# A change to a kernel

A Trainium2 kernel in raw Bass. Each change is traced through the code before it is run; then its result is given, and at the end why.

## The inputs

The reference program's inputs, by name, type and shape:

~~~text
L0_attn_x: float32 [8, 512, 128]
L0_attn_W_qkv: float32 [128, 384]
L0_ffn_gate_weight: float32 [32, 128]
L0_ffn_e_score_correction_bias: float32 [32]
L0_ffn_experts_gate_up: float32 [32, 128, 128]
L0_ffn_experts_down: float32 [32, 128, 64]
L0_ffn_shared_gate_w: float32 [128, 128]
L0_ffn_shared_up_w: float32 [128, 128]
L0_ffn_shared_down_w: float32 [128, 128]
L1_attn_q_w: float32 [128, 128]
L1_attn_q_b: float32 [128]
L1_attn_k_w: float32 [128, 128]
L1_attn_k_b: float32 [128]
L1_attn_v_w: float32 [128, 128]
L1_attn_v_b: float32 [128]
L1_attn_o_w: float32 [128, 128]
L1_attn_o_b: float32 [128]
L1_attn_qn_scale: float32 [128]
L1_attn_kn_scale: float32 [128]
L1_ffn_w_gate: int32 [384, 128]
L1_ffn_w_up: int32 [384, 128]
L1_ffn_w_down: int32 [128, 384]
~~~

## The kernel

This version passes the check below. Parts that the changes do not touch are left out, as marked.

~~~python
import math
from contextlib import ExitStack
import concourse.bass as bass
from concourse import mybir
F32 = mybir.dt.float32
F32R = mybir.dt.float32r
BF16 = mybir.dt.bfloat16
U32 = mybir.dt.uint32
I32 = mybir.dt.int32
ALU = mybir.AluOpType
ACT = mybir.ActivationFunctionType
AX = mybir.AxisListType
P = 128
NB = 8
T = 512
NT = T // P
H = 16
HD = P // H
HG = 4
NG = H // HG
CT = P // HG
PER_O = 2
NO = NG // PER_O
SLOT = CT // PER_O
PARTS = 3
PAIRS = 6
# ... lines 27 to 32 stand in the diff
NE = NG * NT
E = 32
EI = 64
NPAIR = E // 2
FF = NPAIR + 1
TOPG, TOPK, NGRP = 4, 6, 8
ROUTE_SCALE = 2.5
# ... lines 40 to 44 left out
WEIGHT_SCALE = 1.0 / 127.0
S1_N = H * NT
FB = 3
LATE = 8
HH = H // 2
V_AT, Q_AT, K_AT = 16, 24, 34
MT_AT = (48, 11)
OT_AT = (46, 9)
STATS_AT, NORM_AT = 16, 21
# ... lines 54 to 64 stand in the diff
TURNS = [t for n in range(S1_N) for t in [g for g, at in GUEST_AT.items() if at == n] + [n]]
BANK = {t: i % FB for i, t in enumerate(TURNS)}
def exists(turn, b):
    if not isinstance(b, int):
        return True
    if isinstance(turn, int):
# ... lines 71 to 77 left out
def turn_before(turn, b):
    order = TURNS[:TURNS.index(turn)]
    for back in range(2):
# ... lines 81 to 83 left out
        order = TURNS
# ... lines 85 to 94 left out
def layernorm_buffers(ctx, nc, name):
    def sb(n, shape):
        return ctx.enter_context(nc.sbuf_tensor(f"{name}_{n}", shape, F32))
    def sem(n):
        return ctx.enter_context(nc.semaphore(f"{name}_{n}"))
# ... lines 100 to 109 left out
def layernorm_apply(nc, dve, g, ln, b, y):
    X = g["X"]
    dve.wait_ge(ln["pool"], 2 * b + 2)
    for k in range(NT):
        ins = nc.vector.tensor_scalar(X[:, b, k, :], y[:, k, :], ln["mv"][:, k, 0:1], ln["rstd"][:, k:k + 1],
                                      ALU.subtract, ALU.mult)
    ins.then_inc(ln["x_done"], 1)
def layernorm_apply_pool(nc, pool, g, ln, b, y, first=False):
# ... lines 118 to 139 left out
def divide_outputs(nc, att, n, o, rec, done):
    to, spread = outputs_of(att, n), [P, NT, HG, HD]
    for q in range(PER_O):
        ins = nc.vector.tensor_tensor(to[:, :, :, q, :], o[:, :, :, q, 0:HD],
# ... lines 144 to 149 left out
def write_pairs(sp, scratch, parts, n, done):
    dst = scratch.rearrange("r p t -> p r t")
    for k in range(2):
        src = parts[:, n, 0:2, :] if n == 0 else parts[:, n, 1 + k:2 + k, :].broadcast_to([P, 2, T])
        sp.dma_start(dst[:, 2 * k:2 * k + 2, :], src).then_inc(done, 16)
    sp.dma_start(dst[:, 4:6, :], parts[:, n, 0:3:2, :]).then_inc(done, 16)
def read_pairs(sp, scratch, dst, grp, done):
    for i in range(2):
        src = bass.AP(tensor=scratch.tensor, offset=(i * HH + 2 * grp) * T, ap=[[H * T, QKR], [1, 2 * T]])
        sp.dma_start(dst[HALF * i:HALF * i + QKR, 2 * grp:2 * grp + 2, :], src).then_inc(done, 16)
def split_in_parts(eng, ops, src, rest, parts, k, split, parts_done, zero=None):
# ... lines 161 to 183 left out
def attention0(outer, nc, g, x_t, w_qkv, load_more, more_in, e, m, wide):
    X, ident = g["X"], g["ident"]
    scratch = [[nc.dram_tensor(f"parts_{n}{i}", [PAIRS, P, T], BF16).ap() for i in range(2)] for n in "qk"]
    with ExitStack() as ctx:
        def sb(name, shape, dt=F32):
            return ctx.enter_context(nc.sbuf_tensor("a0_" + name, shape, dt))
        def sem(name):
            return outer.enter_context(nc.semaphore("a0_" + name))
# ... lines 192 to 200 left out
        qk, rest = (at_top(name, [P, 2, T], 2 * size + v_size * 4 + i * 2 * T * 4) for i, name in enumerate(("qk", "rest")))
        parts = e["parts0"]
        prob = sb("prob", [P, PSLOTS, UN, T])
        osb = [sb("osb0", [P, T]), e["dsb"]]
# ... lines 205 to 209 left out
        rec, att, ln = e["rec"], e["y"], e["ln0"]
        ps_s = ctx.enter_context(nc.psum_tensor("a0_ps_s", [P, 2, UN, T], F32))
        ps_f = ctx.enter_context(nc.psum_tensor("a0_ps_f", [P, FB, T], F32))
# ... lines 213 to 217 left out
        split, parts_done = sem("split"), sem("parts_done")
# ... lines 219 to 226 left out
        PARTS_C, OUT_C, MAX_C, MP_C = 2, 6 * 16, 2 * 16, 2
# ... lines 228 to 234 left out
        def _(sp):
# ... lines 236 to 241 left out
            def stack(b, p, grp, before=False):
                if before:
                    sp.wait_ge(s2_done, NU * (b - 2) + (grp + 1) * (NU // NG) + S2_C)
                for n, dst in ((0, qs), (1, ks)):
                    read_pairs(sp, scratch[n][p], dst[p], grp, stack_in[grp])
# ... lines 247 to 269 left out
            for i in range(2):
                for half in range(2):
                    src = bass.AP(tensor=g["fill"].tensor, offset=0, ap=[[0, PARTS], [1, HH * T]])
# ... lines 273 to 343 left out
        def _(pe):
# ... lines 345 to 359 left out
                nc.tensor.matmul(ps_f[:, BANK["qk"[n]], :], w[:, n, :], xt[p][:, :], start=True,
                                 stop=True).then_inc((q_done, k_done)[n], 1)
# ... lines 362 to 416 left out
            def s2(b, p, u):
                grp, kt, pair = u // (2 * NT), u // 2 % NT, u % 2
# ... lines 419 to 426 left out
            def pv(b, p, e):
                grp, kt = e // NT, e % NT
# ... lines 429 to 524 left out
        def _(pool):
# ... lines 526 to 528 left out
            def split_max(b, half_no):
                k = 2 * b + half_no
                src = nmax[:, half_no, :, :]
# ... lines 532 to 636 left out
                nc.vector.tensor_copy(m["xh"][:, b, :], self.ps_x).then_inc(m["x_hi"], 1)
                dve.wait_ge(m["x_hi"], b + 1)
                nc.vector.tensor_tensor(m["xl"][:, b, :], self.ps_x, m["xh"][:, b, :],
                                        ALU.subtract).then_inc(m["x_free"], 1)
# ... lines 641 to 653 left out
            nc.gpsimd.tensor_tensor(m["xh"][:, b, :], xt, self.g["zero"][:, :].broadcast_to([P, T]),
                                    ALU.add).then_inc(m["x_split"], 1)
            pool.wait_ge(m["x_split"], 2 * i + 1)
            nc.gpsimd.tensor_tensor(m["xl"][:, b, :], xt, m["xh"][:, b, :], ALU.subtract).then_inc(m["x_split"], 1)
# ... lines 658 to 670 left out
class FirstOutput:
    def __init__(self, nc, g, e, m, osb, rec, att, ln, ot_done, rec_done, att_done, sum_done):
        self.nc, self.g, self.e, self.m, self.osb, self.rec, self.att, self.ln = nc, g, e, m, osb, rec, att, ln
# ... lines 674 to 681 left out
    def tensor(self, pe, ps, j):
        nc, m = self.nc, self.m
        if j == 5:
            pe.wait_ge(self.ln["x_done"], NB)
            pe.wait_ge(self.att_done, NO * NB + 1)
# ... lines 687 to 693 left out
                mm = nc.tensor.matmul(ps[:, k * E:(k + 1) * E], self.e["xt0"][:, k * P:(k + 1) * P], m["gate"][:, :],
                                      start=True, stop=True)
# ... lines 696 to 704 left out
    def vector(self, dve, ps, j):
        nc, e, m, rec, att = self.nc, self.e, self.m, self.rec, self.att
        last = NO * NB - 1
        if j == 0:
# ... lines 709 to 711 left out
            nc.vector.reciprocal(rec[:, :, :, :], o[:, :, :, :, HD]).then_inc(self.rec_done, 1)
# ... lines 713 to 717 left out
        if j == 6:
            dve.wait_ge(m["x_turned"], NB)
            nc.vector.tensor_copy(e["xt0"][:, :], ps).then_inc(m["x_copied"], 1)
            nc.vector.tensor_copy(m["xh"][:, NB - 1, :], ps).then_inc(m["x_hi"], 1)
        if j == 7:
            dve.wait_ge(m["x_hi"], NB - len(X_POOL))
            nc.vector.tensor_tensor(m["xl"][:, NB - 1, :], ps, m["xh"][:, NB - 1, :],
                                    ALU.subtract).then_inc(m["x_free"], 1)
    def gpsimd(self, pool, j):
        if j == 1:
            pool.wait_ge(self.att_done, NO * NB + 1)
            self.nc.gpsimd.tensor_tensor(self.att[:, :, :], self.att[:, :, :], self.X, ALU.add).then_inc(self.sum_done, 1)
        if j == 3:
            layernorm_pool(self.nc, pool, self.g, self.ln, NB - 1)
            layernorm_apply_pool(self.nc, pool, self.g, self.ln, NB - 1, self.att, first=True)
def attention1_early(ctx, nc, first, wide):
    def sem(name):
        return ctx.enter_context(nc.semaphore("a1_" + name))
    e, place = {}, first
    for name, shape, dt in (("xb", [P, NT, P], F32), ("xr", [P, NT, P], F32), ("ms", [P, NT], F32), ("rr", [P, NT], F32),
                            ("xrh", [P, T], F32R), ("xrl", [P, T], F32R), ("turned", [P, 2, T], F32),
                            ("qk", [P, 2, T], F32), ("rest", [P, T], F32), ("parts", [P, 2, PARTS, T], BF16)):
        e[name] = nc.alloc_sbuf_tensor_at("a1_" + name, shape, dt, offset=place)
        place += -(-math.prod(shape[1:]) * (2 if dt == BF16 else 4) // 32) * 32
# ... lines 742 to 748 stand in the diff
    e["dsb"] = ctx.enter_context(nc.sbuf_tensor("moe_dsb", [P, T], F32))
    e["rec"] = ctx.enter_context(nc.sbuf_tensor("a0_rec", [P, NT, HG, PER_O], F32))
    e["ln0"] = layernorm_buffers(ctx, nc, "a0")
    e["y"] = ctx.enter_context(nc.sbuf_tensor("moe_y", [P, NT, P], F32))
    e["ln"] = layernorm_buffers(ctx, nc, "moe")
    e["scratch"] = [[nc.dram_tensor(f"parts1_{n}{i}", [PAIRS, P, T], BF16).ap() for i in range(2)] for n in "qk"]
    for name in ("w_scaled", "x_step", "x_pow", "xr_done", "xrh_done", "f_done", "f_taken", "rope_done", "split",
                 "parts_done", "parts_out"):
        e[name] = sem(name)
# ... lines 758 to 766 stand in the diff
        self.ct_taken = ct_taken
    def tensor(self, pe, k):
        nc, g, e = self.nc, self.g, self.e
        f_done, f_taken, dst = e["f_done"], e["f_taken"], self.ps_t
        if k == HEAD_TURN:
            pe.wait_ge(self.t_taken, self.t_free)
            pe.wait_ge(e["xr_done"], 1)
# ... lines 774 to 781 stand in the diff
            pe.wait_ge(f_taken, i + 1)
            nc.tensor.matmul(dst, e["wh"][:, i, :], e["xrh"][:, :], start=True, stop=False)
# ... lines 784 to 790 stand in the diff
    def scalar(self, act, k):
        nc, e = self.nc, self.e
        if k == HEAD_TURN + 1:
# ... lines 794 to 807 stand in the diff
        nc, e, c = self.nc, self.e, self.c
        turned = e["turned"]
# ... lines 810 to 835 stand in the diff
    def vector(self, dve, k):
        nc, e, x0 = self.nc, self.e, self.g["X"][:, 0, :, :]
        x_step = e["x_step"]
        if k == HEAD_RMS:
            nc.vector.tensor_tensor(e["xr"][:, :, :], x0, x0, ALU.mult).then_inc(x_step, 2)
        if k == HEAD_RMS + 1:
            dve.wait_ge(x_step, 2)
            nc.vector.tensor_reduce(e["ms"][:, :], e["xr"][:, :, :], AX.X, ALU.add).then_inc(x_step, 1)
            dve.wait_ge(x_step, 3)
            nc.vector.tensor_scalar(e["ms"][:, :], e["ms"][:, :], 1.0 / P, RMS_EPS, ALU.mult,
                                    ALU.add).then_inc(x_step, 1)
        if k == HEAD_SCALE:
            dve.wait_ge(e["x_pow"], 1)
            nc.vector.tensor_tensor(e["xr"][:, :, :], x0, e["rr"][:, :].unsqueeze(2).broadcast_to([P, NT, P]),
                                    ALU.mult).then_inc(e["xr_done"], 1)
    def weights(self, dve, j):
        nc, e, c = self.nc, self.e, self.c
# ... lines 853 to 866 stand in the diff
        if k == HEAD_POW:
            pool.wait_ge(e["x_step"], 4)
            nc.gpsimd.tensor_tensor(e["rr"][:, :], e["ms"][:, :], self.g["neg_half"][:, :],
                                    ALU.pow).then_inc(e["x_pow"], 1)
    def sync(self, sp):
        e = self.e
        parts_to_dram(sp, e, 0, 0)
        load_stacks(sp, e, (e["qs0"], e["ks0"]), 0, 0)
def parts_to_dram(sp, e, b, p):
    for n in range(2):
        sp.wait_ge(e["parts_done"], 2 * b + n + 1 + PARTS_C)
        write_pairs(sp, e["scratch"][n][p], e["parts"], n, e["parts_out"])
def load_stacks(sp, e, dsts, b, p):
    sp.wait_ge(e["parts_out"], OUT_C * (b + 1) + OUT_C)
# ... lines 881 to 883 left out
def attention1(ctx, nc, g, c, e, xh, xl, ff):
    X, ident = g["X"], g["ident"]
    with ExitStack() as inner:
        def sb(name, shape, dt=F32):
            return ctx.enter_context(nc.sbuf_tensor("a1_" + name, shape, dt))
        def sem(name):
            return ctx.enter_context(nc.semaphore("a1_" + name))
        w, bqk, norm_scale, vb, ob, cos, sin = (c[n] for n in ATT1_SHAPES)
        xb, xr, ms, rr, xrh, xrl, wh, wl, turned, qk, rest, parts = (
            e[n] for n in ("xb", "xr", "ms", "rr", "xrh", "xrl", "wh", "wl", "turned", "qk", "rest", "parts"))
        xn = xb
        att_t = sb("att_t", [P, T])
        xt = [e["xt0"], sb("xt1", [P, T])]
# ... lines 897 to 900 left out
        osb = sb("osb", [P, 2, T])
        rec = sb("rec", [P, NT, HG, PER_O])
        att = sb("att", [P, NT, P])
        ln = layernorm_buffers(ctx, nc, "a1")
        ps_s = inner.enter_context(nc.psum_tensor("a1_ps_s", [P, 2, UN, T], F32))
        ps_f = inner.enter_context(nc.psum_tensor("a1_ps_f", [P, 2, T], F32))
        ps_o = inner.enter_context(nc.psum_tensor("a1_ps_o", [P, T], F32))
        ps_t = inner.enter_context(nc.psum_tensor("a1_ps_t", [P, NT, P], F32))
        x_step, x_pow, xr_done, xrh_done, f_done, f_taken, rope_done, split, parts_done, parts_out, stack_in = (
# ... lines 910 to 921 left out
        def _(sp):
# ... lines 923 to 928 left out
            for src, ints, _, _ in ff["weights"]:
                sp.dma_start(ints[:, :, :], src).then_inc(ff["in"], 16)
# ... lines 931 to 936 left out
        def _(act):
            def take(dst, src, ready, value, done):
                act.wait_ge(ready, value)
                nc.scalar.activation(dst, src, ACT.Copy).then_inc(done, 1)
            def take_o(b, n):
                act.wait_ge(ot_done, NO * b + n - 1 + OT_C)
                take(osb[:, n, :], ps_o[:, :], pv_done, NE * b + PER_O * NT * (n + 1) + PV_C, o_taken)
            def units(b, p, u0, u1, qk_on, front, back, tail):
                for u in range(u0, u1):
                    if back:
# ... lines 947 to 949 left out
                        nc.scalar.activation(prob[:, u % PSLOTS, :, :], ps_s[:, u % 2, :, :], ACT.Sigmoid,
                                             scale=float(HD) ** -0.5).then_inc(exp_done, 1)
                    if u % 16 == 1 and (back if u > 16 else tail):
                        take_o(*((b, u // 16 - 1) if u > 16 else (b - 1, NO - 1)))
# ... lines 954 to 956 left out
            take_o(NB - 1, NO - 1)
            nc.scalar.activation(e["table"][:, :], g["zero"][:, :], ACT.Silu)
        @block.tensor
        def _(pe):
            pe.sem_inc(s2_done, S2_C)
            pe.sem_inc(pv_done, PV_C)
            pe.sem_inc(ot_done, OT_C)
            def v_product(b, p):
# ... lines 965 to 971 stand in the diff
                    pe.wait_ge(x_step, 4 * b + 1)
                elif k == 1:
                    pe.wait_ge(xr_done, b + 1)
                    if v_too:
                        pe.wait_ge(v_taken, b)
                if k >= 2:
                    pe.wait_ge(f_taken, FN * b + max(k - 1, 2))
                if k < 2:
                    src = (xb, xr)[k]
                    for kt in range(NT):
                        mm = nc.tensor.transpose(ps_f[:, k, kt * P:(kt + 1) * P], src[:, kt, :], g["ident"][:, :])
                else:
                    dst = ps_f[:, k % 2, :]
                    nc.tensor.matmul(dst, wh[:, k - 2, :], xrh[:, :], start=True, stop=False)
                    nc.tensor.matmul(dst, wl[:, k - 2, :], xrh[:, :], start=False, stop=False)
                    mm = nc.tensor.matmul(dst, wh[:, k - 2, :], xrl[:, :], start=False, stop=True)
                mm.then_inc(f_done, 1)
            def s2(b, p, u):
                grp, kt, pair = u // (2 * NT), u // 2 % NT, u % 2
# ... lines 991 to 998 left out
            def pv(b, p, e):
                grp, kt = e // NT, e % NT
                if e == 0:
                    pe.wait_ge(v_taken, b + 1)
                if e % (PER_O * NT) == 0:
                    pe.wait_ge(o_taken, NO * b + grp // PER_O + O_C)
# ... lines 1005 to 1010 left out
            def turn_o(b, n):
                pe.wait_ge(o_taken, NO * b + n + 1 + O_C)
                if n == 0:
                    pe.wait_ge(x_parted, b + XP_C)
                else:
                    pe.wait_ge(att_done, NO * b + n + ATT_C)
                for qt in range(NT):
                    mm = nc.tensor.transpose(ps_t[:, qt, :], osb[:, n, qt * P:(qt + 1) * P], ident[:, :])
                mm.then_inc(ot_done, 1)
            def turn_all(b):
                pe.wait_ge(att_done, NO * (b + 1) + ATT_C)
                for kt in range(NT):
                    mm = nc.tensor.transpose(ps_t[:, kt, :], att[:, kt, :], ident[:, :])
                mm.then_inc(at_done, 1)
# ... lines 1025 to 1031 stand in the diff
                pe.wait_ge(xn_done, b + 1)
                pe.wait_ge(y_taken, b + 1 + Y_C)
                for kt in range(NT):
                    mm = nc.tensor.transpose(ps_t[:, kt, :], xn[:, kt, :], ident[:, :])
                mm.then_inc(x_turned, 1)
            def units(b, p, u0, u1, qk_on, front, back, tail):
                for u in range(u0, u1):
                    if front and u == (V_FIRST_AT if is_first(b) else V1_AT):
# ... lines 1040 to 1061 left out
        def _(dve):
# ... lines 1063 to 1065 left out
            def rms(b):
# ... lines 1067 to 1071 left out
                nc.vector.tensor_tensor(xr[:, :, :], xb[:, :, :], xb[:, :, :], ALU.mult).then_inc(x_step, 1)
                dve.wait_ge(x_step, c + 2)
                nc.vector.tensor_reduce(ms[:, :], xr[:, :, :], AX.X, ALU.add).then_inc(x_step, 1)
                dve.wait_ge(x_step, c + 3)
                nc.vector.tensor_scalar(ms[:, :], ms[:, :], 1.0 / P, RMS_EPS, ALU.mult, ALU.add).then_inc(x_step, 1)
            def scale_x(b):
                dve.wait_ge(x_pow, b + 1)
                nc.vector.tensor_tensor(xr[:, :, :], xb[:, :, :],
                                        rr[:, :].unsqueeze(2).broadcast_to([P, NT, P]), ALU.mult).then_inc(xr_done, 1)
            def take_front(b, p, k):
                dve.wait_ge(f_done, FN * b + k + 1)
                if k == 0:
                    nc.vector.tensor_copy(xt[p][:, :], ps_f[:, k, :]).then_inc(f_taken, 1)
                    return
                if k == 1:
                    nc.vector.tensor_copy(xrh[:, :], ps_f[:, k, :]).then_inc(xrh_done, 1)
# ... lines 1088 to 1103 stand in the diff
                if isinstance(b, int) and b < 2:
                    dve.wait_ge(cleared, 2 * b + 2)
                dve.wait_ge(v_done, b + 1)
                nc.vector.tensor_tensor(v_tiles(va[p])[:, :, :, 0:HD],
                                        ps_f[:, 1, :].rearrange("p (k h d) -> p k h d", k=NT, h=H),
                                        vb[:, :].rearrange("p (h d) -> p h d", h=H).unsqueeze(1).broadcast_to(
                                            [P, NT, H, HD]), ALU.add).then_inc(v_taken, 1)
            def divide(b, n):
                o = output_parts(ps_t[:, :, :].rearrange("p k d -> p (k d)"))
                dve.wait_ge(ot_done, NO * b + n + 1 + OT_C)
                nc.vector.tensor_scalar_add(rec[:, :, :, :], o[:, :, :, :, HD], RENORM_EPS).then_inc(rec_done, 1)
                dve.wait_ge(rec_done, 2 * (NO * b + n) + 1)
                nc.vector.reciprocal(rec[:, :, :, :], rec[:, :, :, :]).then_inc(rec_done, 1)
                dve.wait_ge(rec_done, 2 * (NO * b + n) + 2)
                divide_outputs(nc, att, n, o, rec, att_done)
            def take_all(b):
                dve.wait_ge(at_done, b + 1)
                nc.vector.tensor_copy(att_t[:, :], ps_t[:, :, :]).then_inc(at_taken, 1)
            def add_x(b):
                dve.wait_ge(y_done, b + 1)
                nc.vector.tensor_tensor(att[:, :, :], ps_t[:, :, :],
                                        ob[:, :].unsqueeze(1).broadcast_to([P, NT, P]), ALU.add).then_inc(y_taken, 1)
                dve.wait_ge(y_taken, b + 1 + Y_C)
                nc.vector.tensor_tensor(att[:, :, :], att[:, :, :], X[:, b, :, :], ALU.add).then_inc(sum_done, 1)
# ... lines 1128 to 1134 left out
            def part_x(b):
                src = ps_t[:, :, :].rearrange("p k d -> p (k d)")
                dve.wait_ge(x_turned, b + 1)
                nc.vector.memset(ln["gate"][:, :], 0.0)
                nc.vector.tensor_copy(xh[:, b, :], src).then_inc(x_hi, 1)
                dve.wait_ge(x_hi, b + 1)
                nc.vector.tensor_tensor(xl[:, b, :], src, xh[:, b, :], ALU.subtract).then_inc(x_parted, 1)
            def units(b, p, u0, u1, qk_on, front, back, tail):
                for u in range(u0, u1):
# ... lines 1144 to 1153 left out
                    if back and is_last(b) and u in FFN_W_AT:
                        if u == FFN_W_AT[0]:
                            dve.wait_ge(ff["in"], 16 * len(ff["weights"]))
                            dve.wait_ge(rope_done, 2 * NB + R_C)
# ... lines 1158 to 1177 left out
        def _(pool):
            for i in range(2):
                nc.gpsimd.memset(v_tiles(va[i])[:, :, :, HD + 1:CT], 0.0)
                nc.gpsimd.memset(va[i][:, 0:SLOT], 0.0).then_inc(cleared, 1)
                nc.gpsimd.memset(v_tiles(va[i])[:, :, :, HD:HD + 1], 1.0).then_inc(cleared, 1)
# ... lines 1183 to 1185 left out
            def split_qk(b, n):
                pool.wait_ge(parts_out, OUT_C * b + OUT_C)
                pool.wait_ge(rope_done, 2 * b + n + 1 + R_C)
                split_in_parts(pool, nc.gpsimd, qk[:, n, :], rest[:, :], parts[:, n, :, :], 2 * b + n, split,
                               parts_done, g["zero"][:, :].broadcast_to([P, T]))
# ... lines 1191 to 1194 left out
                    power(b + 2)
                    split_qk(b + 2, 0)
                    split_qk(b + 2, 1)
            layernorm_pool(nc, pool, g, e["ln"], NB - 1)
            power(1)
            layernorm_apply_pool(nc, pool, g, e["ln"], NB - 1, e["y"])
# ... lines 1201 to 1207 stand in the diff
                 y_done, y_taken, sum_done, x_turned, x_hi, x_parted):
        self.nc, self.g, self.w, self.ob, self.osb, self.rec, self.att, self.att_t, self.ln = (
            nc, g, w, ob, osb, rec, att, att_t, ln)
        self.xh, self.xl, self.ot_done, self.rec_done, self.att_done, self.at_done, self.at_taken = (
            xh, xl, ot_done, rec_done, att_done, at_done, at_taken)
        self.y_done, self.y_taken, self.sum_done, self.x_turned, self.x_hi, self.x_parted = (
            y_done, y_taken, sum_done, x_turned, x_hi, x_parted)
        self.X = g["X"][:, NB - 1, :, :]
    def tensor(self, pe, ps, k):
        nc, ident = self.nc, self.g["ident"]
        tiles = ps.rearrange("p (k d) -> p k d", k=NT)
        if k == 0:
            for qt in range(NT):
                mm = nc.tensor.transpose(tiles[:, qt, :], self.osb[:, qt * P:(qt + 1) * P], ident[:, :])
            mm.then_inc(self.ot_done, 1)
        if k == 1:
            pe.wait_ge(self.att_done, NO * NB + 1)
# ... lines 1225 to 1238 left out
    def vector(self, dve, ps, k):
        nc, g, ln, rec, att = self.nc, self.g, self.ln, self.rec, self.att
        tiles = ps.rearrange("p (k d) -> p k d", k=NT)
        last = NO * NB - 1
        if k == 0:
            o = output_parts(ps)
            dve.wait_ge(self.ot_done, last + 1 + 2)
            nc.vector.tensor_scalar_add(rec[:, :, :, :], o[:, :, :, :, HD], RENORM_EPS).then_inc(self.rec_done, 1)
            dve.wait_ge(self.rec_done, 2 * last + 1)
            nc.vector.reciprocal(rec[:, :, :, :], rec[:, :, :, :]).then_inc(self.rec_done, 1)
            dve.wait_ge(self.rec_done, 2 * last + 2)
            divide_outputs(nc, att, NO - 1, o, rec, self.att_done)
        if k == 1:
            dve.wait_ge(self.at_done, NB)
            nc.vector.tensor_copy(self.att_t[:, :], ps).then_inc(self.at_taken, 1)
# ... lines 1254 to 1272 left out
def shared(ctx, nc, x, ident_in, fill):
    def sb(name, shape):
        return ctx.enter_context(nc.sbuf_tensor("g_" + name, shape, F32))
    def sem(name):
        return ctx.enter_context(nc.semaphore(name))
# ... lines 1278 to 1291 left out
def router_buffers(ctx, nc, g):
    def sb(name, shape, dt=F32):
        return ctx.enter_context(nc.sbuf_tensor("r_" + name, shape, dt))
# ... lines 1295 to 1298 left out
    r["weights"] = nc.dram_tensor("r_weights", [NB * E, T], F32).ap()
# ... lines 1300 to 1305 left out
NEVER, TAKEN = 3.0e38, -3.0e38
def route_step(nc, eng, ops, g, r, b, k):
# ... lines 1308 to 1310 left out
    def largest(values):
        v.memset(r["carrier"][:, :], 0.0)
        for t in range(NT):
            ins = v.max(r["top"][:, t, :], values[:, t, :])
        return ins
    def take_out(left, need, values):
        v.memset(r["carrier"][:, :], 0.0)
        for t in range(NT):
            ins = v.match_replace(left[:, t, :], need[:, t, :], values[:, t, :], TAKEN)
# ... lines 1320 to 1322 left out
    if k == 0:
        ins = v.tensor_scalar(e1[:, :, :], g["exp_logits"][:, bass.ds(b * NT, NT), :], 1.0, None, ALU.add)
    elif k == 1:
        ins = v.reciprocal(score[:, :, :], e1[:, :, :])
    elif k == 2:
        ins = v.tensor_tensor(sfc[:, :, :], score[:, :, :], g["bias"][:, :].unsqueeze(1).broadcast_to([P, NT, E]),
                              ALU.add)
    elif k == 3:
        ins = v.tensor_reduce(r["gmax"][:, :, :], sfc[:, :, :].rearrange(groups, g=NGRP), AX.X, ALU.max)
    elif k == 4:
        ins = largest(r["gmax"])
    elif k == 5:
        ins = v.tensor_copy(r["gneed"][:, :, 0:TOPG], r["top"][:, :, 0:TOPG])
    elif k == 6:
        ins = take_out(r["gleft"], r["gneed"], r["gmax"])
    elif k == 7:
        sfc_g = sfc[:, :, :].rearrange(groups, g=NGRP)
        ins = v.scalar_tensor_tensor(sfc_g, r["gleft"][:, :, :].unsqueeze(3).broadcast_to([P, NT, NGRP, E // NGRP]),
                                     TAKEN, sfc_g, ALU.is_equal, ALU.mult)
    elif k == 8:
        ins = largest(sfc)
    elif k == 9:
        ins = v.tensor_copy(r["need"][:, :, 0:TOPK], r["top"][:, :, 0:TOPK])
    elif k == 10:
        ins = take_out(r["left"], r["need"], sfc)
    elif k == 11:
        ins = v.scalar_tensor_tensor(score[:, :, :], r["left"][:, :, :], TAKEN, score[:, :, :], ALU.is_equal, ALU.mult)
    elif k == 12:
        ins = v.tensor_reduce(den[:, :], score[:, :, :], AX.X, ALU.add)
    elif k == 13:
        ins = v.tensor_scalar_add(den[:, :], den[:, :], 1e-20)
    elif k == 14:
        ins = v.reciprocal(den[:, :], den[:, :])
    elif k == 15:
        ins = v.scalar_tensor_tensor(score[:, :, :], score[:, :, :], ROUTE_SCALE,
                                     den[:, :].unsqueeze(2).broadcast_to([P, NT, E]), ALU.mult, ALU.mult)
    ins.then_inc(vec, 1)
def feed_forward(nc, g, name, n_un, xh, xl, wg, wu, wd, m, first, after):
    with ExitStack() as ctx:
        def sb(n, shape, dt=F32):
            return ctx.enter_context(nc.sbuf_tensor(f"{name}_{n}", shape, dt))
        def sem(n):
            return ctx.enter_context(nc.semaphore(f"{name}_{n}"))
# ... lines 1366 to 1369 left out
        RG = 3
# ... lines 1371 to 1380 left out
        ln = after[0]["ln"] if after else layernorm_buffers(ctx, nc, name)
        ps = ctx.enter_context(nc.psum_tensor(f"{name}_ps", [P, 8, T], F32))
        ps_g, ps_u, ps_d, ps_t = ps[:, 0:RG, :], ps[:, RG:2 * RG, :], ps[:, 6, :], ps[:, 7, :]
# ... lines 1384 to 1431 left out
        if routed:
            @block.sync
            def _(sp):
# ... lines 1435 to 1437 left out
                def load_weights(b, j):
# ... lines 1439 to 1444 left out
                    for i in range(2):
                        src = r["weights"][bass.ds(b * E + 2 * j + i, 1), :].broadcast_to([EI, T])
# ... lines 1447 to 1618 left out
                dve.sem_inc(head.e["rope_done"], R_C)
# ... lines 1620 to 1644 left out
                pool.sem_inc(head.e["parts_done"], PARTS_C)
# ... lines 1646 to 1648 left out
def last_stage(nc, g, last, xh, xl, wg, wu, wd, out):
    with ExitStack() as ctx:
        def sb(n, shape, dt=F32):
            return ctx.enter_context(nc.sbuf_tensor("ff_" + n, shape, dt))
        def sem(n):
            return ctx.enter_context(nc.semaphore("ff_" + n))
        X = g["X"]
        N, LAG, RG, RH = NB * NH3, 3, 3, 4
# ... lines 1657 to 1661 left out
        ln = layernorm_buffers(ctx, nc, "ff")
        ps = ctx.enter_context(nc.psum_tensor("ff_ps", [P, 8, T], F32))
# ... lines 1664 to 1782 left out
def prepare_ffn_weights(nc, dve, ff, w, n):
# ... lines 1784 to 1787 left out
    if n % 4 == 0:
        ins = nc.vector.tensor_copy(w, ints[:, :, :])
    elif n % 4 == 1:
        ins = nc.vector.tensor_scalar(w, w, WEIGHT_SCALE, None, ALU.mult)
    elif n % 4 == 2:
        ins = nc.vector.tensor_copy(hi[:, :, :], w)
    else:
        ins = nc.vector.tensor_tensor(lo[:, :, :], w, hi[:, :, :], ALU.subtract)
    ins.then_inc(done, 1)
def program(nc, ident, fill, x, x_t, w_qkv, gate_t, bias, wg, wu, wd, w1, b1, v_b, o_b, qn, kn, cos, sin,
            fg, fu, fd, out):
    with ExitStack() as ctx:
# ... lines 1800 to 1807 left out
        with ExitStack() as part:
            def sb(name, shape, dt=F32, ctx=part):
                return ctx.enter_context(nc.sbuf_tensor(name, shape, dt))
            def sem(name):
                return part.enter_context(nc.semaphore("moe_" + name))
            g["bias"], g["exp_logits"] = sb("moe_bias", [P, E]), sb("moe_exp", [P, NB * NT, E])
# ... lines 1814 to 1817 left out
            m["xh"], m["xl"] = (nc.alloc_sbuf_tensor_at(f"moe_x{n}", [P, NB, T], F32R, offset=wide + i * NB * T * 4)
                                for i, n in enumerate("hl"))
# ... lines 1820 to 1823 left out
            def load_moe(sp):
                for dst, src, done in zip(raw, (wg, wu, wd), m["w_in"]):
                    sp.dma_start(dst[:, :, :], src).then_inc(done, 16)
                sp.dma_start(m["gate"][:, :], gate_t).then_inc(moe_in, 16)
                sp.dma_start(g["bias"][:, :], bass.AP(tensor=bias.tensor, offset=0,
                                                      ap=[[0, P], [1, E]])).then_inc(moe_in, 16)
            def load_attention1(sp):
                for dst, src in ((c1["w"][:, :, :], w1), (c1["bqk"][:, :], b1), (c1["cos"][:, :], cos),
                                 (c1["sin"][:, :], sin), (c1["norm_scale"][:, 0:1], qn),
                                 (c1["norm_scale"][:, 1:2], kn),
                                 (c1["vb"][:, :], bass.AP(tensor=v_b.tensor, offset=0, ap=[[0, P], [1, P]])),
                                 (c1["ob"][:, :], bass.AP(tensor=o_b.tensor, offset=0, ap=[[0, P], [1, P]]))):
                    sp.dma_start(dst, src).then_inc(c1_in, 16)
# ... lines 1837 to 1847 left out
        with ExitStack() as part:
            def sb(name, shape, dt=F32):
                return part.enter_context(nc.sbuf_tensor(name, shape, dt))
            shape = [P, NH3, P]
            ff = {"in": part.enter_context(nc.semaphore("ff_in")), "done": part.enter_context(nc.semaphore("ff_done")),
                  "weights": [(src, sb("ff_i" + n, shape, I32), sb("ff_whi" + n, shape, F32R),
                               sb("ff_wlo" + n, shape, F32R)) for n, src in (("g", fg), ("u", fu), ("d", fd))]}
            xh, xl = sb("ff_xh", [P, NB, T], F32R), sb("ff_xl", [P, NB, T], F32R)
            last = attention1(part, nc, g, c1, early, xh, xl, ff)
            last_stage(nc, g, last, xh, xl, *(w[2:] for w in ff["weights"]), out)
def layouts(i):
    import numpy as np
    r = {}
    r["ident"] = np.eye(P, dtype=np.float32)
    r["fill"] = np.ones(HH * T).astype("bfloat16")
    x = np.asarray(i["L0_attn_x"])
    r["x"] = x
    r["x_t"] = np.ascontiguousarray(x.reshape(NB * T, P).T)
# ... lines 1866 to 1872 stand in the diff
    r["bias"] = np.asarray(i["L0_ffn_e_score_correction_bias"])
    gu = np.asarray(i["L0_ffn_experts_gate_up"])
    for n, (a, shared_w) in {"wg": (gu[:, :EI], i["L0_ffn_shared_gate_w"]),
                             "wu": (gu[:, EI:], i["L0_ffn_shared_up_w"])}.items():
        rows = np.concatenate([a.reshape(E * EI, P), np.asarray(shared_w)], 0)
        r[n] = np.ascontiguousarray(rows.T.reshape(P, FF, P))
    down = np.asarray(i["L0_ffn_experts_down"]).transpose(0, 2, 1).reshape(E * EI, P)
# ... lines 1880 to 1895 stand in the diff
    return r
def kernel(**inputs):
    import concourse.bacc as _bacc
    from concourse import mybir as _mybir
    from concourse.bass_utils import run_bass_kernel_spmd as _run
    nc = _bacc.Bacc("TRN2", target_bir_lowering=False, num_devices=1)
    arrays, args = {}, []
    for name, a in layouts(inputs).items():
        arrays[f"in_{name}"] = a
        args.append(nc.dram_tensor(f"in_{name}", a.shape, _mybir.dt.from_np(a.dtype), kind="ExternalInput").ap())
# ... lines 1906 to 1909 left out
~~~

## The check

Each version is built for the chip and then run in the instruction-level simulator with its race detector on. The run must end, and the outputs must be finite and agree with the reference within bounds. A version can fail by a data race, a semaphore race, a deadlock, NaN or inf, wrong values, a read of memory that it has not written, or a refusal by the build. The simulator fills memory that was never written with NaN and refuses most reads of bytes that still belong to an earlier tile. The race detector takes semaphore waits and drains, with what follows from them, as order. Queue order serves between TensorE's matmuls and transposes, except in the row-tile case below; on another engine it does not order a compute instruction's write after an earlier compute instruction's read, whatever the distance. It also counts as data races, when nothing orders them, two engines on one PSUM bank and 32-partition quadrant, reads included; two matmuls from different row tiles of one tiling mode into one bank and quadrant; and two Pool instructions in which different Q7 cores both read or both write the same 16 partitions, the cores being counted from each operand's start partition. A wait on an engine's compute instruction covers its earlier compute instructions. Most reads of SBUF or PSUM bytes last written under another tensor's name are refused, padding included.

## Change 1, to the kernel above

~~~diff
--- before.py
+++ after.py
@@ -27,6 +27,7 @@
 QKR = PAIRS * HD
 MXR = QKR + PARTS
 HALF = P // 2
+PAIR_DIMS = HD // 2
 UN = 2
 NU = NG * NT * (HG // UN)
 PSLOTS = 4
@@ -54,11 +55,11 @@
 LOOP_U = 12
 LOOP_U1 = 16
 V1_AT, RMS_AT, SCALE_AT = 2, 16, 19
-FRONT_AT = (18, 20, 22, 24, 26, 28)
-FIRST_AT, V_FIRST_AT = (3, 5, 7, 9, 11, 13), 15
+FRONT_AT = (18, 20, 24, 28)
+FIRST_AT, V_FIRST_AT = (3, 5, 8, 11), 15
 FFN_W_AT = range(LOOP_U1 + 2, LOOP_U1 + 14)
 TURN_AT, ALL_AT, PROJECT_AT, NORM1_AT, X_AT = 4, 6, 8, 10, 15
-ATT1_SHAPES = {"w": [P, 6, P], "bqk": [P, 4], "norm_scale": [P, 2], "vb": [P, P], "ob": [P, P], "cos": [P, T],
+ATT1_SHAPES = {"w": [P, 4, P], "bqk": [P, 2], "norm_scale": [P, 2], "vb": [P, P], "ob": [P, P], "cos": [P, T],
                "sin": [P, T]}
 GUEST_AT = {"v": V_AT, "q": Q_AT, "k": K_AT, "max0": MT_AT[0], "max1": MT_AT[1],
             "o0": OT_AT[0], "o1": OT_AT[1]}
@@ -742,7 +743,7 @@
     for i, name in enumerate(("qs0", "ks0")):
         e[name] = nc.alloc_sbuf_tensor_at("a1_" + name, [P, HH, T], BF16, offset=wide + i * NB * T * 4)
     home = nc.sbuf_base
-    for name, shape, dt in (("wh", [P, 4, P], F32R), ("wl", [P, 4, P], F32R), ("xt0", [P, T], F32)):
+    for name, shape, dt in (("wh", [P, 2, P], F32R), ("wl", [P, 2, P], F32R), ("xt0", [P, T], F32)):
         e[name] = ctx.enter_context(nc.sbuf_tensor("a1_" + name, shape, dt))
     e["table"] = ctx.enter_context(nc.sbuf_tensor("a1_table", [P, 1], F32))
     e["parts0"] = nc.alloc_sbuf_tensor_at("a0_parts", [P, 2, PARTS, T], BF16, offset=home)
@@ -758,9 +759,15 @@
     e["head"] = [sem(f"head_{n}") for n in "qk"]
     e["stack_in"] = [[sem(f"stack_in{i}{j}") for j in range(NG)] for i in range(2)]
     return e
-PARTS_C, OUT_C, R_C, FN = 2, 6 * 16, 1, 6
-HEAD_RMS, HEAD_POW, HEAD_SCALE, HEAD_TURN, HEAD_Q, HEAD_X = 0, 2, 3, 6, 13, 17
+PARTS_C, OUT_C, R_C, FN = 2, 6 * 16, 1, 4
+HEAD_RMS, HEAD_POW, HEAD_SCALE, HEAD_TURN, HEAD_Q, HEAD_X = 0, 2, 3, 6, 13, 16
 HEAD_W = 12
+def rotary_products(nc, turned, ps, bias, cos, sin, taken):
+    nc.vector.scalar_tensor_tensor(turned[:, 0, :], ps, bias, cos[:, :], ALU.add, ALU.mult)
+    for to, src in ((0, HALF), (HALF, 0)):
+        ins = nc.vector.scalar_tensor_tensor(turned[to:to + HALF, 1, :], ps[src:src + HALF, :], bias[src:src + HALF, :],
+                                             sin[src:src + HALF, :], ALU.add, ALU.mult)
+    ins.then_inc(taken, 1)
 class Head:
     def __init__(self, nc, g, e, c, ps_t, t_taken, t_free, ct_taken):
         self.nc, self.g, self.e, self.c, self.ps_t, self.t_taken, self.t_free = nc, g, e, c, ps_t, t_taken, t_free
@@ -774,8 +781,8 @@
             for kt in range(NT):
                 mm = nc.tensor.transpose(dst[:, kt * P:(kt + 1) * P], e["xr"][:, kt, :], g["ident"][:, :])
             mm.then_inc(f_done, 1)
-        if HEAD_Q <= k < HEAD_Q + 4:
-            i = k - HEAD_Q
+        if k in (HEAD_Q, HEAD_Q + 2):
+            i = (k - HEAD_Q) // 2
             pe.wait_ge(e["w_scaled"], 4)
             if i == 0:
                 pe.wait_ge(self.ct_taken, NB)
@@ -784,7 +791,7 @@
             nc.tensor.matmul(dst, e["wl"][:, i, :], e["xrh"][:, :], start=False, stop=False)
             nc.tensor.matmul(dst, e["wh"][:, i, :], e["xrl"][:, :], start=False, stop=True).then_inc(f_done, 1)
         if k == HEAD_X:
-            pe.wait_ge(f_taken, 5)
+            pe.wait_ge(f_taken, 3)
             for kt in range(NT):
                 mm = nc.tensor.transpose(dst[:, kt * P:(kt + 1) * P], g["X"][:, 0, kt, :], g["ident"][:, :])
             mm.then_inc(f_done, 1)
@@ -794,14 +801,14 @@
             act.wait_ge(e["f_done"], 1)
             nc.scalar.activation(e["xrh"][:, :], self.ps_t, ACT.Copy).then_inc(e["xrh_done"], 1)
         if k == HEAD_X + 1:
-            act.wait_ge(e["f_done"], 6)
+            act.wait_ge(e["f_done"], 4)
             nc.scalar.activation(e["xt0"][:, :], self.ps_t, ACT.Copy).then_inc(e["f_taken"], 1)
         for n in range(2):
             hi = 2 * n
-            if k == HEAD_Q + 3 + 2 * n:
+            if k == HEAD_Q + 2 + 2 * n:
                 act.wait_ge(e["rope_done"], n + 1 + R_C)
                 nc.scalar.activation(e["parts"][:, n, hi, :], e["qk"][:, n, :], ACT.Copy).then_inc(e["head"][n], 1)
-            if k == HEAD_Q + 6 + 2 * n:
+            if k == HEAD_Q + 5 + 2 * n:
                 act.wait_ge(e["head"][n], 2)
                 nc.scalar.activation(e["parts"][:, n, 1, :], e["rest"][:, :], ACT.Copy).then_inc(e["head"][n], 1)
     def vector_first(self, dve, k):
@@ -810,26 +817,23 @@
         if k == HEAD_TURN + 2:
             dve.wait_ge(e["xrh_done"], 1)
             nc.vector.tensor_tensor(e["xrl"][:, :], self.ps_t, e["xrh"][:, :], ALU.subtract).then_inc(e["f_taken"], 1)
-        if HEAD_Q + 1 <= k < HEAD_Q + 5:
-            i = k - HEAD_Q - 1
-            dve.wait_ge(e["f_done"], i + 2)
-            if i == 2:
-                dve.wait_ge(e["rope_done"], 1 + R_C)
-            nc.vector.scalar_tensor_tensor(turned[:, i % 2, :], self.ps_t, c["bqk"][:, i:i + 1],
-                                           c[("cos", "sin")[i % 2]][:, :], ALU.add, ALU.mult).then_inc(e["f_taken"], 1)
-            if i % 2:
-                dve.wait_ge(e["f_taken"], i + 2)
-                nc.vector.tensor_tensor(e["qk"][:, i // 2, :], turned[:, 0, :], turned[:, 1, :],
-                                        ALU.add).then_inc(e["rope_done"], 1)
+        if k in (HEAD_Q + 1, HEAD_Q + 3):
+            n = (k - HEAD_Q) // 2
+            dve.wait_ge(e["f_done"], n + 2)
+            if n:
+                dve.wait_ge(e["rope_done"], n + R_C)
+            rotary_products(nc, turned, self.ps_t, c["bqk"][:, n:n + 1], c["cos"], c["sin"], e["f_taken"])
+            dve.wait_ge(e["f_taken"], n + 2)
+            nc.vector.tensor_tensor(e["qk"][:, n, :], turned[:, 0, :], turned[:, 1, :], ALU.add).then_inc(e["rope_done"], 1)
         for n in range(2):
             hi, lo = 2 * n, 2 - 2 * n
-            if k == HEAD_Q + 5 + 2 * n:
+            if k == HEAD_Q + 4 + 2 * n:
                 dve.wait_ge(e["head"][n], 1)
                 if n:
                     dve.wait_ge(e["parts_done"], 1 + PARTS_C)
                 nc.vector.tensor_tensor(e["rest"][:, :], e["qk"][:, n, :], e["parts"][:, n, hi, :],
                                         ALU.subtract).then_inc(e["head"][n], 1)
-            if k == HEAD_Q + 7 + 2 * n:
+            if k == HEAD_Q + 6 + 2 * n:
                 dve.wait_ge(e["head"][n], 3)
                 nc.vector.tensor_tensor(e["parts"][:, n, lo, :], e["rest"][:, :], e["parts"][:, n, 1, :],
                                         ALU.subtract).then_inc(e["parts_done"], 1)
@@ -853,14 +857,14 @@
         w, w_scaled = c["w"], e["w_scaled"]
         if j == HEAD_W:
             for n in range(2):
-                nc.vector.tensor_scalar(w[:, 2 * n:2 * n + 2, :], w[:, 2 * n:2 * n + 2, :],
+                nc.vector.tensor_scalar(w[:, n, :], w[:, n, :],
                                         c["norm_scale"][:, n:n + 1], None, ALU.mult).then_inc(w_scaled, 1)
         if j == HEAD_W + 1:
             dve.wait_ge(w_scaled, 2)
-            nc.vector.tensor_copy(e["wh"][:, :, :], w[:, 0:4, :]).then_inc(w_scaled, 1)
+            nc.vector.tensor_copy(e["wh"][:, :, :], w[:, 0:2, :]).then_inc(w_scaled, 1)
         if j == HEAD_W + 2:
             dve.wait_ge(w_scaled, 3)
-            nc.vector.tensor_tensor(e["wl"][:, :, :], w[:, 0:4, :], e["wh"][:, :, :],
+            nc.vector.tensor_tensor(e["wl"][:, :, :], w[:, 0:2, :], e["wh"][:, :, :],
                                     ALU.subtract).then_inc(w_scaled, 1)
     def gpsimd(self, pool, k):
         nc, e = self.nc, self.e
@@ -965,7 +969,7 @@
                 pe.wait_ge(f_taken, FN * (b + 1))
                 for kt in range(NT):
                     mm = nc.tensor.matmul(ps_f[:, 1, kt * P:(kt + 1) * P], xt[p][:, kt * P:(kt + 1) * P],
-                                          w[:, 4, :], start=True, stop=True)
+                                          w[:, 2, :], start=True, stop=True)
                 mm.then_inc(v_done, 1)
             def front_use(b, p, k, v_too):
                 if k == 0:
@@ -1025,7 +1029,7 @@
             def project(b):
                 pe.wait_ge(at_taken, b + 1)
                 for kt in range(NT):
-                    mm = nc.tensor.matmul(ps_t[:, kt, :], att_t[:, kt * P:(kt + 1) * P], w[:, 5, :],
+                    mm = nc.tensor.matmul(ps_t[:, kt, :], att_t[:, kt * P:(kt + 1) * P], w[:, 3, :],
                                           start=True, stop=True)
                 mm.then_inc(y_done, 1)
             def turn_x_next(b):
@@ -1088,16 +1092,12 @@
                     dve.wait_ge(xrh_done, b + 1)
                     nc.vector.tensor_tensor(xrl[:, :], ps_f[:, k, :], xrh[:, :], ALU.subtract).then_inc(f_taken, 1)
                     return
-                n = (k - 2) // 2
-                if k % 2 == 0:
-                    dve.wait_ge(parts_done, 2 * b + n - 1 + PARTS_C)
-                    dve.wait_ge(rope_done, 2 * b + n + R_C)
-                nc.vector.scalar_tensor_tensor(turned[:, k % 2, :], ps_f[:, k % 2, :], bqk[:, k - 2:k - 1],
-                                               (cos, sin)[k % 2][:, :], ALU.add, ALU.mult).then_inc(f_taken, 1)
-                if k % 2:
-                    dve.wait_ge(f_taken, FN * b + k + 1)
-                    nc.vector.tensor_tensor(qk[:, n, :], turned[:, 0, :], turned[:, 1, :],
-                                            ALU.add).then_inc(rope_done, 1)
+                n = k - 2
+                dve.wait_ge(parts_done, 2 * b + n - 1 + PARTS_C)
+                dve.wait_ge(rope_done, 2 * b + n + R_C)
+                rotary_products(nc, turned, ps_f[:, n, :], bqk[:, n:n + 1], cos, sin, f_taken)
+                dve.wait_ge(f_taken, FN * b + k + 1)
+                nc.vector.tensor_tensor(qk[:, n, :], turned[:, 0, :], turned[:, 1, :], ALU.add).then_inc(rope_done, 1)
             def take_v(b, p):
                 if not isinstance(b, int) or b >= 2:
                     dve.wait_ge(pv_done, NE * (b - 1) + PV_C)
@@ -1201,7 +1201,7 @@
             split_qk(1, 0)
             split_qk(1, 1)
             walk(pool, units, LOOP_U1, False)
-    return LastOutput(nc, g, w[:, 5, :], ob, osb[:, NO - 1, :], rec, att, att_t, ln, xh[:, NB - 1, :], xl[:, NB - 1, :],
+    return LastOutput(nc, g, w[:, 3, :], ob, osb[:, NO - 1, :], rec, att, att_t, ln, xh[:, NB - 1, :], xl[:, NB - 1, :],
                       ot_done, rec_done, att_done, at_done, at_taken, y_done, y_taken, sum_done, x_turned, x_hi, x_parted)
 class LastOutput:
     def __init__(self, nc, g, w, ob, osb, rec, att, att_t, ln, xh, xl, ot_done, rec_done, att_done, at_done, at_taken,
@@ -1866,7 +1866,6 @@
     dims, at = np.divmod(np.arange(P), H)
     heads = at % HH * 2 + at // HH
     order = heads * HD + dims
-    turned = heads * HD + (dims ^ 1)
     w = np.asarray(i["L0_attn_W_qkv"])
     r["w_qkv"] = np.ascontiguousarray(np.concatenate([w[:, :P][:, order], w[:, P:2 * P][:, order], w[:, 2 * P:]], 1))
     r["gate_t"] = np.ascontiguousarray(np.asarray(i["L0_ffn_gate_weight"]).T)
@@ -1880,16 +1879,19 @@
     down = np.concatenate([down, np.asarray(i["L0_ffn_shared_down_w"]).T], 0)
     r["wd"] = np.ascontiguousarray(down.reshape(FF, P, P).transpose(1, 0, 2))
     q, k, v, o = (np.asarray(i[f"L1_attn_{n}_w"]).T for n in "qkvo")
-    r["w1"] = np.ascontiguousarray(np.stack([q[:, order], q[:, turned], k[:, order], k[:, turned], v, o], 1))
+    dims = dims % PAIR_DIMS * 2 + dims // PAIR_DIMS
+    order = heads * HD + dims
+    r["w1"] = np.ascontiguousarray(np.stack([q[:, order], k[:, order], v, o], 1))
     qb, kb = np.asarray(i["L1_attn_q_b"]), np.asarray(i["L1_attn_k_b"])
-    r["b1"] = np.ascontiguousarray(np.stack([qb[order], qb[turned], kb[order], kb[turned]], 1))
+    r["b1"] = np.ascontiguousarray(np.stack([qb[order], kb[order]], 1))
     r["v_b"], r["o_b"] = np.asarray(i["L1_attn_v_b"]), np.asarray(i["L1_attn_o_b"])
     r["qn"] = np.asarray(i["L1_attn_qn_scale"]).reshape(P, 1)
     r["kn"] = np.asarray(i["L1_attn_kn_scale"]).reshape(P, 1)
     inv = (1.0 / np.float32(10000.0) ** (np.arange(0, HD, 2, dtype=np.float32) / np.float32(HD))).astype(np.float32)
     freq = inv[dims % (HD // 2)][:, None] * np.arange(T, dtype=np.float32)[None, :]
     r["cos"] = np.cos(freq).astype(np.float32)
-    r["sin"] = (np.sin(freq) * np.where(dims % 2, 1, -1)[:, None]).astype(np.float32)
+    sin = (np.sin(freq) * np.where(dims % 2, 1, -1)[:, None]).astype(np.float32)
+    r["sin"] = np.ascontiguousarray(np.concatenate([sin[HALF:], sin[:HALF]]))
     for n, a in (("fg", "gate"), ("fu", "up")):
         r[n] = np.ascontiguousarray(np.asarray(i["L1_ffn_w_" + a]).T.reshape(P, NH3, P))
     r["fd"] = np.ascontiguousarray(np.asarray(i["L1_ffn_w_down"]).T.reshape(NH3, P, P).transpose(1, 0, 2))
~~~

### Trace

1. Hunks in order.
   - `PAIR_DIMS = 4`.
   - Schedules `FRONT_AT` and `FIRST_AT` drop from six entries to four; `w` becomes [P, 4, P] and `bqk` [P, 2].
   - `wh` and `wl` become [P, 2, P]. They sit at `home`, under `parts0`.
   - `FN = 4`, `HEAD_X = 16`, and a new `rotary_products`.
   - `Head.tensor`, `scalar` and `vector_first` are renumbered on `f_done`, `f_taken`, `rope_done`, `head`, `parts_done`.
   - `weights` scales `w[:, n, :]`; V reads `w[:, 2, :]`, the projection `w[:, 3, :]`.
   - `take_front` uses `rotary_products` on `ps_f[:, n, :]`.
   - `layouts`: new `dims`, `order`, `w1`, `b1`, and a half-swapped `sin`.

2. Values. Is the partner of partition p really p ± 64? `dims = p // 16` runs 0..7, and `dims % 4 * 2 + dims // 4` gives 0,2,4,6 for partitions 0..63 and 1,3,5,7 for 64..127. `heads` depends only on `p % 16`, so p and p+64 share a head and hold d and d^1. The old code fetched the partner as `dims ^ 1`. Same pairing.
   The sine: `turned[0:64, 1]` uses `sin[64:128]`, which `np.concatenate([sin[HALF:], sin[:HALF]])` fills with the original rows 0..63, the signs of the output rows. The other half is symmetric. Bias is taken at `src` with the same rows as the PSUM input, so it follows the partner. `cos` and `freq` use the new `dims`. Q and K share the permutation, so the per-head product is unchanged. `read_pairs` steps 16 rows, which collects a head's eight dims in whatever order. Values agree.

3. Legality of the three instructions. The second is PSUM [64:128], SBUF scalar `bias[64:128]`, SBUF `sin[64:128]`, out `turned[0:64]`. There is one PSUM tensor input, allowed by the Trainium skill's PSUM page, and one SBUF tensor input. The skill's VectorE page refuses SBUF inputs whose start partitions differ, pointer scalar included; here both start at `src`. The hang clause needs two SBUF tensor inputs, which none of these has. Starts 0 and 64 with 64 partitions are quadrant-aligned. All 128 partitions of `turned[:, 1, :]` are written by the two trips. The increment is on the last instruction, and a wait on it covers the earlier two.

4. Head counts. `f_done`: turn 1, Q 2, K 3, X 4. `f_taken`: xrl 1, Q 2, K 3, `xt0` copy 4. PE at k=13 (i=0) waits `f_taken` 1; at k=15 (i=1) it waits 2, from DVE k=14; `HEAD_X` waits 3, from DVE k=16. DVE waits `f_done` n+2 = 2, 3, then `f_taken` n+2 = 2, 3. ACT waits 4. Before, X stood at 17 beside the last product at 17, so the shared step is the same shape, and DVE's k=16 needs only PE's k=15. No cycle.

5. Does `turned` get overwritten while its sum is read? For n=1, `dve.wait_ge(e["rope_done"], n + R_C)` waits for 2, which is the initial 1 plus Q's sum. Closed.

6. Head splits. ACT k=15 and 17 (waits `rope_done` 2, 3), DVE k=17 and 19, ACT k=18 and 20, DVE k=19 and 21. At DVE k=19 the loop runs n=0's low part first, raising `parts_done` to 3, then n=1 waits `1 + PARTS_C` = 3. The low part is issued before the wait, so this closes.

7. Loop counts for b=1: `f_taken` begins at 4; xt gives 5, xrl 6, Q 7, K 8. PE waits `FN * b + max(k - 1, 2)` = 6 for k=2 and k=3. Bank 0 was released at 5, bank 1 at 6. DVE k=2 waits `f_done` 7, then `f_taken` 7. V waits `FN * (b + 1)` = 8, after which bank 1 is free; for b=0 it waits 4, met by the head. `rope_done`: b=1, n=0 waits 2+1 = 3, the head's total. `parts_done` waits 2b+n-1+2, the split of the previous batch's same n. For b=7, `f_taken` ends at 32 and `rope_done` at 17 = `2 * NB + R_C`. All meet.

8. Weights. `w_scaled` rises 1, 2 from the scaling, 3 from `wh`, 4 from `wl`; PE waits 4. Index i is 0 or 1 in `wh`, and k-2 is 0 or 1 in the loop. `w1` stacks q, k, v, o, so 2 and 3 are V and O; `LastOutput` takes 3.

9. Space at `home`. `parts0` is 2·3·512·2 = 6144 bytes. Before: `wh` 2048 + `wl` 2048 + `xt0` 2048 = 6144, an exact cover. Now 1024 + 1024 + 2048 = 4096; `table` follows at 4096 (32 bytes padded), and `dsb` lies at 4128..6176. So `parts0` bytes 4128..6144 are `dsb`, within `parts[:, 1, 1, :]` and `parts[:, 1, 2, :]`. In attention0 `osb = [sb("osb0", [P, T]), e["dsb"]]`, so layer 0's second output buffer now shares bytes with K's parts. This is a real new overlap, apparently unplanned.

10. Does the overlap meet in time? K parts for the next batch follow the guest `"k"` at turn 34; `write_pairs` copies them to DRAM, and `stack` loads for the next batch's first scores. `osb[1]` is transposed by guest `"o1"` at turn 9. So the order appears to be: parts written (about 35 on), DMA read, next batch's first scores, `osb[1]` written shortly before turn 9, read at 9, parts written again after 34.
    - Parts write after `osb[1]` read: the K matmul at turn 34 comes after the turn-9 transposes in PE program order and increments `k_done`; a wait on that covers the earlier transposes. This closes if the splits follow from `k_done`, as they must to have data.
    - `osb[1]` write after the parts DMA read: ACT must wait for the last pv of that output. If that pv stands after the next batch's first scores, PE has by then waited on `stack_in`, whose load waits on `parts_out` covering all six DMAs. The lines that place pv and the copy are left out.
    - Each read then finds bytes last written under its own name, since both tensors are wholly rewritten every trip.

11. `table` inside `parts0`: the printed write is the Silu activation at the end of attention1, long after. Whether attention0 writes it is left out. `wh`, `wl` and `xt0` shared bytes with `parts0` before; their printed uses come after attention0.

12. Schedules. `FRONT_AT[1]` = 20 still follows `SCALE_AT` = 19, and the last entry stays 28. `FIRST_AT` ends at 11, before V at 15. Four entries match FN = 4.

13. Weighing. Counts, legality and values close. The riskiest access is the `dsb` write and read over K's parts. `GUEST_AT`'s turns 34 and 9 alternate the two uses, with `k_done` ordering one way and the stack loads the other. The order rests partly on unprinted placement, so a data race there remains the main way to fail. The forecast is a pass, with moderate confidence.

Verdict before the run: it passes the check (chance of passing: 57 in 100).

### Result

The version failed with a data race.

~~~text
RaceCondition: Single-core race (core 0)
WRITE(moe_dsb) without proper synchronization with prior op READ(a0_parts_61) that updates a0_parts_out to 352, but this WRITE only waited on a0_parts_out >= 288. The prior op is SDMA packets on HWDGE queue of SP (qSPDynamicHW) engines 0,1,2,3,4,5,6,7,8,9,10,11,12,13,14,15 (#74 on engine 0).
Prior Instruction I-213 :  SP DMACopy wait:S[a0_parts_done]>=R[SP_tmp_210] out=[dt.bfloat16@parts_k0_set:[[512, 128], [65536, 2], [1, 512]]] in=[dt.bfloat16@a0_parts_61_set+2048:[[3072, 128], [0, 2], [1, 512]]] queue=qSPDynamicHW mode=Copy oob_is_err=True cce_op=AluOpType.bypass single_packet=False ant_dge_precooked=True  update:S[a0_parts_out]+=16
Current Instruction I-576 : ACT Activation wait:S[a0_pv_done]>=R[Activation_tmp_573] out=[dt.float32@moe_dsb_set:[[512, 128], [1, 512]]] in=[dt.float32@a0_ps_o_set:[[512, 128], [1, 512]], 0, 1, 0] func=ActivationFunctionType.Copy  update:S[a0_o_taken]++1
~~~

## Trying a fix

Step 9 found the overlap; step 10 wrongly cleared it. I-213 reads `parts[:, 1, 1, :]` from element 2048, byte 4096; I-576 writes `dsb`, bytes 4128 to 6176. That read raises `a0_parts_out` to 352; the write is covered only to 288. Restore the 6144-byte cover.

~~~diff
--- before.py
+++ after.py
@@ -744,5 +744,6 @@
         e[name] = nc.alloc_sbuf_tensor_at("a1_" + name, [P, HH, T], BF16, offset=wide + i * NB * T * 4)
     home = nc.sbuf_base
-    for name, shape, dt in (("wh", [P, 2, P], F32R), ("wl", [P, 2, P], F32R), ("xt0", [P, T], F32)):
+    for name, shape, dt in (("wh", [P, 2, P], F32R), ("wl", [P, 2, P], F32R), ("spare", [P, T], F32),
+                            ("xt0", [P, T], F32)):
         e[name] = ctx.enter_context(nc.sbuf_tensor("a1_" + name, shape, dt))
     e["table"] = ctx.enter_context(nc.sbuf_tensor("a1_table", [P, 1], F32))
~~~

The sizes become 1024 + 1024 + 2048 + 2048 = 6144, so `parts0` ends where `table` starts, and `xt0` returns to bytes 4096 to 6144. `spare` is never accessed. It takes back the 2048 bytes saved, so these tensors need no more than before the change. The counts were not touched. The remaining risk is a second fault in the left-out front schedule of attention1, which the early stop may have hidden; that weighs less than the exact cover. Chance of passing: 85 in 100.

The patched version passed the check.

The pass confirms that the restored cover ends the race and that no second fault shows in the simulator; the patched version was not run on a chip. The patch cures the fault by moving `table` and `dsb` clear of `parts0`, with no added wait. It gives up the 2048 bytes per partition that the smaller `wh` and `wl` freed. `xt1`, also [P, T], might fill the gap instead of an unused `spare`; that is untried.

## Why change 1 failed

A tensor placed with `alloc_sbuf_tensor_at` reserves nothing: `e["parts0"]` lies over whatever is allocated next from `home`. On every byte that two tensors share, a write to one must be ordered against the other's accesses. In the kernel before the change, `wh`, `wl` and `xt0` ended exactly where `parts0` ended, so attention0's output copies and the DMAs of `write_pairs` shared no bytes there.

The Trainium skill, on its page "DMA: Bandwidth & Descriptors", says only the full semaphore count means a DMA's data has landed. The order ACT holds does not include that count, so a chip could send wrong K parts to DRAM.

The trace in hindsight. Step 10 went wrong. Step 9 had called the overlap real; step 10 then excused it by a timeline, "PE has by then waited on `stack_in`, whose load waits on `parts_out` covering all six DMAs". The printed `stack` waits only `s2_done`, and that only when `before` is set, ahead of `read_pairs`; a `parts_out` wait before it stands in no printed line of attention0 and was assumed, as was that the conflicting `osb[1]` write comes after those scores. The run shows that the order ACT holds falls short of the read. The lost cover, with no printed wait between the two users, was reason enough to forecast a race.

Step 10's claim that each read finds its own name's bytes rests on the same unproved order. Step 13 repeats the false step when it counts "the stack loads" as ordering `osb[1]`'s write after the parts are read. The counts in steps 4 to 8 agree with the printed lines, and the patched version passes with them unchanged.

To carry over. When a change shrinks, moves or removes buffers that lie under a tensor placed with `alloc_sbuf_tensor_at`, add up the cover again and see which later allocation slides under it. Where one user of a new overlap writes, treat it as a race until an order between the users, direct or through a chain of waits, can be read from the code.
